# Ordering of the two-slot attention-output buffer between quantisation and the next bias add on the vector engine

A Trainium2 kernel in raw Bass, reviewed for correctness before it was run.

## The reference

~~~python
import numpy as np
import jax
import jax.numpy as jnp
def _softmax(x, axis=-1):
    return jax.nn.softmax(x, axis=axis)
def _gelu(x):
    return jax.nn.gelu(x, approximate=True)
def _silu(x):
    return jax.nn.silu(x)
def _sigmoid(x):
    return jax.nn.sigmoid(x)
def _layernorm(x, axis=-1, eps=1e-05):
    m = jnp.mean(x, axis=axis, keepdims=True)
    v = jnp.var(x, axis=axis, keepdims=True)
    return (x - m) / jnp.sqrt(v + eps)
def _scatter_add(tgt, idx, src, axis=0):
    return tgt.at[idx].add(src)
def _segment_sum(src, seg, n):
    return jax.ops.segment_sum(src, seg, n)
kernel_name = 'mk_sandwich_d1_jaxref_r2_b83cda'
def setup_inputs(seed: int=0):
    np.random.seed(seed)
    _w = jnp.asarray
    def _L0_attn_setup():
        import jax, jax.numpy as jnp
        import numpy as np
        B, T, D = (2, 1024, 512)
        H = 16
        DH = D // H
        EPS = 1e-06
        def _feature_map(x):
            return jax.nn.elu(x) + 1.0
        key = jax.random.key(seed)
        ks = jax.random.split(key, 9)
        s = 0.02
        return {'x': jax.random.normal(ks[0], (B, T, D), dtype=jnp.float32), 'Wq': jax.random.normal(ks[1], (D, D), dtype=jnp.float32) * s, 'bq': jnp.zeros((D,), dtype=jnp.float32), 'Wk': jax.random.normal(ks[2], (D, D), dtype=jnp.float32) * s, 'bk': jnp.zeros((D,), dtype=jnp.float32), 'Wv': jax.random.normal(ks[3], (D, D), dtype=jnp.float32) * s, 'bv': jnp.zeros((D,), dtype=jnp.float32), 'Wo': jax.random.normal(ks[4], (D, D), dtype=jnp.float32) * s, 'bo': jnp.zeros((D,), dtype=jnp.float32)}
    _L0_attn_in = _L0_attn_setup()
    def _L0_ffn_setup():
        import jax, jax.numpy as jnp
        import numpy as np
        BLOCK_SIZE = 32
        FP6_E2M3_MAX = 7.5
        def _build_fp6_e2m3_grid():
            vals = set()
            for bits in range(64):
                s = bits >> 5 & 1
                e = bits >> 3 & 3
                m = bits & 7
                v = m / 8.0 if e == 0 else (1.0 + m / 8.0) * 2.0 ** (e - 1)
                vals.add(-v if s else v)
            return np.array(sorted(vals), dtype=np.float32)
        _GRID = jnp.asarray(_build_fp6_e2m3_grid())
        def _nearest_on_grid(x, grid):
            idx = jnp.clip(jnp.searchsorted(grid, x), 0, grid.shape[0] - 1)
            idx_lo = jnp.maximum(idx - 1, 0)
            v_hi = grid[idx]
            v_lo = grid[idx_lo]
            return jnp.where(jnp.abs(x - v_lo) <= jnp.abs(x - v_hi), v_lo, v_hi)
        def _mx_quantize(t, eps=1e-30):
            rows, K = t.shape
            blocks = t.reshape(rows, K // BLOCK_SIZE, BLOCK_SIZE)
            scales = jnp.maximum(jnp.max(jnp.abs(blocks), axis=-1) / FP6_E2M3_MAX, eps)
            q = _nearest_on_grid(blocks / scales[..., None], _GRID)
            return (q, scales)
        key = jax.random.key(seed)
        k1, k2, k3 = jax.random.split(key, 3)
        x = jax.random.normal(k1, (8, 4096, 512), dtype=jnp.float32)
        weight = jax.random.normal(k2, (512, 512), dtype=jnp.float32) * 0.02
        bias = jax.random.normal(k3, (512,), dtype=jnp.float32) * 0.02
        return {'x': x, 'weight': weight, 'bias': bias}
    _L0_ffn_in = _L0_ffn_setup()
    _d = {'L0_attn_x': _L0_attn_in['x'], 'L0_attn_Wq': _L0_attn_in['Wq'], 'L0_attn_bq': _L0_attn_in['bq'], 'L0_attn_Wk': _L0_attn_in['Wk'], 'L0_attn_bk': _L0_attn_in['bk'], 'L0_attn_Wv': _L0_attn_in['Wv'], 'L0_attn_bv': _L0_attn_in['bv'], 'L0_attn_Wo': _L0_attn_in['Wo'], 'L0_attn_bo': _L0_attn_in['bo'], 'L0_ffn_weight': _L0_ffn_in['weight'], 'L0_ffn_bias': _L0_ffn_in['bias']}
    _x0 = _d['L0_attn_x']
    _d['L0_attn_x'] = jax.random.normal(jax.random.fold_in(jax.random.key(seed), 1), (4, 4096, 512), dtype=_x0.dtype)
    del _x0
    return _d
def reference(L0_attn_x, L0_attn_Wq, L0_attn_bq, L0_attn_Wk, L0_attn_bk, L0_attn_Wv, L0_attn_bv, L0_attn_Wo, L0_attn_bo, L0_ffn_weight, L0_ffn_bias):
    def _L0_attn_ref(x, Wq, bq, Wk, bk, Wv, bv, Wo, bo):
        import jax, jax.numpy as jnp
        import numpy as np
        B, T, D = (2, 1024, 512)
        H = 16
        DH = D // H
        EPS = 1e-06
        def _feature_map(x):
            return jax.nn.elu(x) + 1.0
        b, t, d = x.shape
        q = (x @ Wq.T + bq).reshape(b, t, H, DH).transpose(0, 2, 1, 3)
        k = (x @ Wk.T + bk).reshape(b, t, H, DH).transpose(0, 2, 1, 3)
        v = (x @ Wv.T + bv).reshape(b, t, H, DH).transpose(0, 2, 1, 3)
        q = _feature_map(q)
        k = _feature_map(k)
        kv = jnp.einsum('bhtd,bhte->bhtde', k, v)
        kv_cum = jnp.cumsum(kv, axis=2)
        numerator = jnp.einsum('bhtd,bhtde->bhte', q, kv_cum)
        k_cum = jnp.cumsum(k, axis=2)
        denominator = jnp.einsum('bhtd,bhtd->bht', q, k_cum)
        denominator = jnp.maximum(denominator, EPS)[..., None]
        out = numerator / denominator
        out = out.transpose(0, 2, 1, 3).reshape(b, t, d)
        return out @ Wo.T + bo
    def _L0_ffn_ref(x, weight, bias):
        import jax, jax.numpy as jnp
        import numpy as np
        BLOCK_SIZE = 32
        FP6_E2M3_MAX = 7.5
        def _build_fp6_e2m3_grid():
            vals = set()
            for bits in range(64):
                s = bits >> 5 & 1
                e = bits >> 3 & 3
                m = bits & 7
                v = m / 8.0 if e == 0 else (1.0 + m / 8.0) * 2.0 ** (e - 1)
                vals.add(-v if s else v)
            return np.array(sorted(vals), dtype=np.float32)
        _GRID = jnp.asarray(_build_fp6_e2m3_grid())
        def _nearest_on_grid(x, grid):
            idx = jnp.clip(jnp.searchsorted(grid, x), 0, grid.shape[0] - 1)
            idx_lo = jnp.maximum(idx - 1, 0)
            v_hi = grid[idx]
            v_lo = grid[idx_lo]
            return jnp.where(jnp.abs(x - v_lo) <= jnp.abs(x - v_hi), v_lo, v_hi)
        def _mx_quantize(t, eps=1e-30):
            rows, K = t.shape
            blocks = t.reshape(rows, K // BLOCK_SIZE, BLOCK_SIZE)
            scales = jnp.maximum(jnp.max(jnp.abs(blocks), axis=-1) / FP6_E2M3_MAX, eps)
            q = _nearest_on_grid(blocks / scales[..., None], _GRID)
            return (q, scales)
        batch_shape = x.shape[:-1]
        in_features = x.shape[-1]
        x2 = x.astype(jnp.float32).reshape(-1, in_features)
        w2 = weight.astype(jnp.float32)
        xq, xs = _mx_quantize(x2)
        wq, ws = _mx_quantize(w2)
        xd = (xq * xs[..., None]).reshape(x2.shape)
        wd = (wq * ws[..., None]).reshape(w2.shape)
        out = xd @ wd.T + bias
        return out.reshape(*batch_shape, -1)
    x = L0_attn_x
    x = x + _layernorm(_L0_attn_ref(_layernorm(x, axis=-1), L0_attn_Wq, L0_attn_bq, L0_attn_Wk, L0_attn_bk, L0_attn_Wv, L0_attn_bv, L0_attn_Wo, L0_attn_bo), axis=-1)
    x = x + _layernorm(_L0_ffn_ref(_layernorm(x, axis=-1), L0_ffn_weight, L0_ffn_bias), axis=-1)
    return x
_drawn_inputs = setup_inputs
def setup_inputs(seed=0):
    import zlib
    import numpy as np
    out = dict(_drawn_inputs(seed))
    spreads = {'L0_attn_bq': (0.0, 2.0),
     'L0_attn_bk': (0.0, 2.0),
     'L0_attn_bv': (0.0, 0.1),
     'L0_attn_bo': (0.0, 0.1)}
    factors = {'L0_attn_Wq': 22.352, 'L0_attn_Wk': 5.803}
    for name, (base, spread) in spreads.items():
        noise = np.random.default_rng([zlib.crc32(name.encode()), seed]).standard_normal(out[name].shape)
        drawn = base * np.exp(spread * noise) if base else spread * noise
        out[name] = jnp.asarray(drawn.astype(out[name].dtype))
    for name, factor in factors.items():
        out[name] = (out[name] * factor).astype(out[name].dtype)
    return out
~~~

## The kernel before

This version failed with a data race:

~~~text
RaceCondition: Single-core race (core 0)
WRITE(o_buf) without proper synchronization with prior op READ(o_buf) which is DVE instruction #113, but this WRITE is only synchronized with DVE instructions through #112.
Prior Instruction I-2951 : DVE TensorTensor out=[dt.float8e4@q8_set:[[2048, 128], [1, 512]]] in=[dt.float32@o_buf_set:[[1024, 128], [1, 512]], dt.float32@rxs_set:[[64, 128], [1, 16], [0, 32]]] op=AluOpType.mult  update:S[q8_set]++1
Current Instruction I-2955 : DVE TensorTensor wait:S[o_mm]>=3 out=[dt.float32@o_buf_set:[[1024, 128], [1, 512]]] in=[dt.float32@work0_set:[[512, 128], [1, 512]], dt.float32@bias_o_set:[[512, 128], [1, 512]]] op=AluOpType.add  update:S[o_biased]++1
~~~

Parts that the change does not touch are left out, as marked.

~~~python
from contextlib import ExitStack
import concourse.bass as bass
from concourse import mybir
F32 = mybir.dt.float32
F32R = mybir.dt.float32r
FP8 = mybir.dt.float8e4
ALU = mybir.AluOpType
ACT = mybir.ActivationFunctionType
AX_X = mybir.AxisListType.X
P = 128
NSEQ, LEN, D = 4, 4096, 512
HEADS, DH = 16, 32
G = D // P
HPG = P // DH
TILES = LEN // P
ROWS = NSEQ * P
BLOCK = 32
NBLK = D // BLOCK
FP6_MAX = 7.5
MX_EPS = 1e-30
DEN_EPS = 1e-6
LN_EPS = 1e-5
FP8_SHIFT = 64.0
SEG = 4 + P
CARRY = 3
W0, W1, W2 = range(3)
BANK_ORDER = [
# ... lines 28 to 34 left out
BANK_OF = dict(BANK_ORDER)
STAGES = [stage for stage, _ in BANK_ORDER]
# ... lines 37 to 43 left out
def build(nc, x, wq, wk, wv, wo, wf, bq, bk, bv, bo, bf, consts, out):
    ctx = ExitStack()
    with ctx:
        def sb(name, shape, dt=F32):
            return ctx.enter_context(nc.sbuf_tensor(name, shape, dt))
        def ps(name, shape):
            return ctx.enter_context(nc.psum_tensor(name, shape, F32))
        def sem(name):
            return ctx.enter_context(nc.semaphore(name))
# ... lines 53 to 75 left out
        KT = sb("KT", [P, G, NSEQ, SEG])
        QT = sb("QT", [P, G, ROWS])
        V = sb("V", [P, NSEQ, D])
# ... lines 79 to 84 left out
        A = sb("A", [P, HPG, G, P])
        S = sb("S", [P, NSEQ, G, DH])
# ... lines 87 to 101 left out
        F_PLACE = [0, 1, 0, 2]
# ... lines 103 to 182 left out
        rxs_set = sem("rxs_set")
        q8_set = sem("q8_set")
        xdT_set = sem("xdT_set")
        f_biased = sem("f_biased")
# ... lines 187 to 192 left out
        STAGE = {"k": V[:], "q": QT[:], "v": past_att[:].rearrange("p b j t -> p b (j t)"),
                 "o": kc[:].rearrange("p g b t -> p (g b t)")[:, 0:G * D].rearrange("p (g d) -> p g d", g=G)}
        W_DRAM = {"k": wk, "q": wq, "v": wv, "o": wo}
        W_ORDER = "kqov"
        N_SMALL = 7
# ... lines 198 to 587 left out
                        act.wait_ge(xd_tr, count(i - 1, b))
                        nc.scalar.copy(xdT_hi[b % 2], by_group(bank(("xd", b))[:])).then_inc(xdT_hi_set, 1)
                def f_norm(b):
                    if prev:
                        norm(i - 1, "f", b, f_out[b], f_out[b]).then_inc(f_normed, 1)
                k(0)
                if first:
                    high("q")
                if prev:
                    o_norm(i - 1, 2)
                    r_norm(i - 1, 1)
                xd_hi(0)
                k(1)
                if first:
                    high("o")
                if prev:
                    o_norm(i - 1, 3)
                k(2)
                if prev:
                    r_norm(i - 1, 2)
                k(3)
                if first:
                    high("v")
                xd_hi(1)
                if prev:
                    r_norm(i - 1, 3)
                f_norm(0)
                q(0)
                q(1)
                xd_hi(2)
                if first:
                    wf_high(0)
                    wf_high(1)
                f_norm(1)
                q(2)
                q(3)
                if first:
                    wf_high(2)
                    wf_high(3)
                    selectors()
                xd_hi(3)
                if nxt:
                    x_norm(i + 1, 0)
                kn(0)
                f_norm(2)
                for j in range(HPG):
                    past(j)
                seed(0)
                f_norm(3)
                if nxt:
                    x_hi(i + 1, 0)
                    x_norm(i + 1, 1)
                o_hi(0)
                kn(1)
                seed(1)
                if nxt:
                    x_hi(i + 1, 1)
                    x_norm(i + 1, 2)
                o_hi(1)
                kn(2)
                if cur:
                    o_norm(i, 0)
                seed(2)
                if nxt:
                    x_hi(i + 1, 2)
                    x_norm(i + 1, 3)
                o_hi(2)
                kn(3)
                if cur:
                    r_norm(i, 0)
                seed(3)
                if nxt:
                    x_hi(i + 1, 3)
                if cur:
                    o_norm(i, 1)
                o_hi(3)
                state()
            for b in range(NSEQ):
                x_norm(0, b)
                x_hi(0, b)
                if b == 1:
                    high("k")
            act.wait_ge(minus_set, 1)
            turn(0, False, True, True)
            with act.Fori(1, TILES - 1) as i:
                turn(i, True, True, True)
            turn(TILES - 1, True, True, False)
            turn(TILES, True, False, False)
        @block.vector
        def _(dve):
            def low(m):
                dve.wait_ge(w_hi_set, 1 + W_ORDER.index(m))
                nc.vector.tensor_tensor(w_lo[m][:], STAGE[m], w_hi[m][:].bitcast(F32),
                                        ALU.subtract).then_inc(w_lo_set, 1)
                dve.wait_ge(w_lo_set, 1 + W_ORDER.index(m))
            def wf_low(g):
                dve.wait_ge(wf_hi_set, 1 + g)
                nc.vector.tensor_tensor(w_lo["f"][:, g, :], wf_bank[g % 2][:], w_hi["f"][:, g, :].bitcast(F32),
                                        ALU.subtract).then_inc(wf_lo_set, 1)
            def quantise_wf():
                dve.wait_ge(wf_loaded, 16)
                wf_blocks = A[:].rearrange("p j g t -> p (j g t)").rearrange("p (n k) -> p n k", k=BLOCK)
                w8 = q8[:].rearrange("p b d -> p (b d)").rearrange("p (n k) -> p n k", k=BLOCK)
                wide = [P, G * NBLK, BLOCK]
                nc.vector.tensor_reduce(w_amax[:], wf_blocks, AX_X, ALU.max,
                                        apply_absolute_value=True).then_inc(wf_quantised, 1)
                dve.wait_ge(wf_quantised, 1)
                ws = xs[:].rearrange("p b n -> p (b n)")
                rws = rxs[:].rearrange("p b n -> p (b n)")
                nc.vector.tensor_scalar(ws, w_amax[:], FP8_SHIFT / FP6_MAX, FP8_SHIFT * MX_EPS,
                                        ALU.mult, ALU.max).then_inc(wf_quantised, 1)
                dve.wait_ge(wf_quantised, 2)
                nc.vector.reciprocal(rws, ws).then_inc(wf_quantised, 1)
                dve.wait_ge(wf_quantised, 3)
                nc.vector.tensor_tensor(w8, wf_blocks, rws.unsqueeze(2).to_broadcast(wide), ALU.mult,
                                        saturate=False).then_inc(w8_set, 1)
                dve.wait_ge(w8_set, 1)
                nc.vector.tensor_tensor(wf_blocks, w8, ws.unsqueeze(2).to_broadcast(wide),
                                        ALU.mult).then_inc(wf_quantised, 1)
            def stats(tile, n, b, src):
                nc.vector.bn_stats(bn[n][:, b, :], src).then_inc(seen[n], 1)
                wait_apart(dve, seen[n], count(tile, b))
                nc.vector.bn_aggr(mv[n][:, b, :], bn[n][:, b, :]).then_inc(joined[n], 1)
                dve.wait_ge(joined[n], count(tile, b))
                nc.vector.tensor_scalar(ve[n][:, b:b + 1], mv[n][:, b, 1:2], LN_EPS, None,
                                        ALU.add).then_inc(var_set[n], 1)
            def x_stats(tile, b):
                dve.wait_ge(x_in_loaded[b], 16 * count(tile, 0, 1))
                stats(tile, "x", b, x_in[:, b, :])
            def x_lo(tile, b):
                dve.wait_ge(xT_hi_set, count(tile, b))
                cols = slice(b * P, (b + 1) * P)
                nc.vector.tensor_tensor(xT_lo[:, :, cols], by_group(bank(("x", b))[:]),
                                        xT_hi[:, :, cols].bitcast(F32), ALU.subtract).then_inc(xT_set, 1)
            def turn(i, prev, cur, nxt):
                first = isinstance(i, int) and i == 0
                def phi(dst, g, bias_plus_1, exp_done, done):
                    dve.wait_ge(exp_done, count(i, g))
                    nc.vector.scalar_tensor_tensor(dst, by_seq(score_bank[g][:].rearrange("p g t -> p (g t)")),
                                                   bias_plus_1[:, g:g + 1], by_seq(exp_t[:, g % 2, :]),
                                                   ALU.add, ALU.max).then_inc(done, 1)
                def phi_k(g):
                    if cur:
                        phi(tokens(KT, g), g, bias_k_plus_1, k_exp, k_set)
                def phi_q(g):
                    if cur:
                        phi(by_seq(QT[:, g, :]), g, bias_q_plus_1, q_exp, q_set)
                def scan(g):
                    if cur:
                        dve.wait_ge(k_set, count(i, g))
                        if first and g == 0:
                            dve.wait_ge(carry_zeroed, 1)
                            dve.wait_ge(seq_set, 2)
                        nc.vector.tensor_tensor_scan(kc[:, g, :, :].rearrange("p b t -> p (b t)"),
                                                     in_seq[:].rearrange("p b t -> p (b t)"),
                                                     KT[:, g, :, :].rearrange("p b t -> p (b t)"),
                                                     0.0, ALU.mult, ALU.add).then_inc(scanned, 1)
                        dve.wait_ge(scanned, count(i, g))
                        nc.vector.tensor_copy(KT[:, g, :, CARRY], kc[:, g, :, SEG - 1]).then_inc(kc_set, 1)
                def product(g):
                    if cur:
                        dve.wait_ge(q_set, count(i, g))
                        dve.wait_ge(kc_set, count(i, g))
                        kcq(nc.vector, g).then_inc(kcq_set[1], 1)
                def v_bias(b):
                    if cur:
                        dve.wait_ge(v_mm, count(i, b))
                        nc.vector.tensor_tensor(V[:, b, :], bank(("v", b))[:], bias_v[:], ALU.add).then_inc(v_set, 1)
                def invert():
                    if cur:
                        dve.wait_ge(den_mm, count(i, 0, 1))
                        nc.vector.tensor_scalar(den[:], bank(("den", 0))[:, 0:P], DEN_EPS, None,
                                                ALU.max).then_inc(den_clamped, 1)
                        dve.wait_ge(den_clamped, count(i, 0, 1))
                        nc.vector.reciprocal(rinv[:], den[:]).then_inc(den_inverted, 1)
                        dve.wait_ge(den_inverted, count(i, 0, 1))
                        nc.vector.tensor_copy(rinv_hi[:], rinv[:]).then_inc(rden_hi_set, 1)
                        dve.wait_ge(rden_hi_set, count(i, 0, 1))
                        nc.vector.scalar_tensor_tensor(rden[:], rinv_hi[:].bitcast(F32), minus_low[:, 0:1], rinv[:],
                                                       ALU.mult, ALU.add).then_inc(rden_set, 1)
                def divide(b):
                    if cur:
                        dve.wait_ge(bc_mm, count(i, b))
                        cols = slice(b * P, (b + 1) * P)
                        nc.vector.tensor_tensor(QT[:, :, cols], score_bank[b][:], QT[:, :, cols],
                                                ALU.mult).then_inc(qn_set, 1)
                def mask(b):
                    if cur:
                        for j in range(HPG):
                            dve.wait_ge(score_mm, count(i, b * HPG + j, 16))
                            nc.vector.tensor_tensor(A[:, j, :, :], score_bank[j][:],
                                                    causal[:].unsqueeze(1).to_broadcast([P, G, P]),
                                                    ALU.mult).then_inc(a_set, 1)
                def o_lo(b):
                    if cur:
                        dve.wait_ge(oT_hi_set, count(i, b))
                        nc.vector.tensor_tensor(oT_lo[:], by_group(bank(("att", b))[:]), oT_hi[:].bitcast(F32),
                                                ALU.subtract).then_inc(oT_set, 1)
                def o_bias(tile, b):
                    dve.wait_ge(o_mm, count(tile, b))
                    nc.vector.tensor_tensor(o_buf[:, b % 2, :], bank(("o", b))[:], bias_o[:],
                                            ALU.add).then_inc(o_biased, 1)
                    dve.wait_ge(o_biased, count(tile, b))
                    stats(tile, "o", b, o_buf[:, b % 2, :])
                def r_stats(tile, b):
                    dve.wait_ge(r_set, count(tile, b))
                    stats(tile, "r", b, x_res[:, b, :])
                def quantise(tile, b):
                    z = o_buf[:, b % 2, :]
                    zb = z.rearrange("p (n k) -> p n k", k=BLOCK)
                    dve.wait_ge(r_normed, count(tile, b))
                    nc.vector.tensor_reduce(amax[:, b, :], zb, AX_X, ALU.max,
                                            apply_absolute_value=True).then_inc(amax_set, 1)
                    dve.wait_ge(amax_set, count(tile, b))
                    nc.vector.tensor_scalar(xs[:, b, :], amax[:, b, :], FP8_SHIFT / FP6_MAX, FP8_SHIFT * MX_EPS,
                                            ALU.mult, ALU.max).then_inc(xs_set, 1)
                    dve.wait_ge(xs_set, count(tile, b))
                    nc.vector.reciprocal(rxs[:, b, :], xs[:, b, :]).then_inc(rxs_set, 1)
                    wait_apart(dve, rxs_set, count(tile, b))
                    nc.vector.tensor_tensor(q8[:, b, :].rearrange("p (n k) -> p n k", k=BLOCK), zb,
                                            rxs[:, b, :].unsqueeze(2).to_broadcast([P, NBLK, BLOCK]),
                                            ALU.mult, saturate=False).then_inc(q8_set, 1)
                def xd_lo(b):
                    if prev:
                        dve.wait_ge(xdT_hi_set, count(i - 1, b))
                        nc.vector.tensor_tensor(xdT_lo[b % 2], by_group(bank(("xd", b))[:]),
                                                xdT_hi[b % 2].bitcast(F32), ALU.subtract).then_inc(xdT_set, 1)
                def f_bias(b):
                    if prev:
                        dve.wait_ge(f_mm, count(i - 1, b))
                        if b < 3:
                            stores = (i - 1) * F_PLACE.count(F_PLACE[b]) + b // 2
                            dve.wait_ge(f_place_free[F_PLACE[b]], 16 * (1 + stores))
                        nc.vector.tensor_tensor(f_out[b], bank(("f", b))[:], bias_f[:], ALU.add).then_inc(f_biased, 1)
                def f_stats(b):
                    if prev:
                        dve.wait_ge(f_biased, count(i - 1, b))
                        stats(i - 1, "f", b, f_out[b])
                phi_k(0)
                if first:
                    low("q")
                if prev:
                    o_bias(i - 1, 3)
                xd_lo(0)
                if prev:
                    quantise(i - 1, 1)
                phi_k(1)
                if first:
                    low("o")
                if prev:
                    r_stats(i - 1, 2)
                scan(0)
                phi_k(2)
                if first:
                    quantise_wf()
                if prev:
                    r_stats(i - 1, 3)
                f_bias(0)
                f_stats(0)
                scan(1)
                if prev:
                    quantise(i - 1, 2)
                phi_k(3)
                xd_lo(1)
                scan(2)
                if prev:
                    quantise(i - 1, 3)
                phi_q(0)
                scan(3)
                if nxt:
                    x_stats(i + 1, 0)
                phi_q(1)
                f_bias(1)
                f_stats(1)
                xd_lo(2)
                if first:
                    wf_low(0)
                    wf_low(1)
                    low("v")
                if nxt:
                    x_stats(i + 1, 1)
                phi_q(2)
                product(2)
                if nxt:
                    x_stats(i + 1, 2)
                phi_q(3)
                product(3)
                if first:
                    wf_low(2)
                    wf_low(3)
                    dve.wait_ge(small_loaded, 16 * N_SMALL)
                f_bias(2)
                xd_lo(3)
                v_bias(0)
                invert()
                f_stats(2)
                f_bias(3)
                for b in range(NSEQ):
                    divide(b)
                f_stats(3)
                v_bias(1)
                if nxt:
                    x_stats(i + 1, 3)
                v_bias(2)
                mask(0)
                v_bias(3)
                if nxt:
                    x_lo(i + 1, 0)
                o_lo(0)
                mask(1)
                if cur:
                    o_bias(i, 0)
                if nxt:
                    x_lo(i + 1, 1)
                o_lo(1)
                mask(2)
                if cur:
                    r_stats(i, 0)
                    o_bias(i, 1)
                if nxt:
                    x_lo(i + 1, 2)
                o_lo(2)
                mask(3)
                if nxt:
                    x_lo(i + 1, 3)
                if cur:
                    quantise(i, 0)
                o_lo(3)
                if cur:
                    o_bias(i, 2)
                    r_stats(i, 1)
            for b in range(NSEQ):
                x_stats(0, b)
            x_lo(0, 0)
            x_lo(0, 1)
            dve.wait_ge(qk_bias_loaded, 16 * 2)
            nc.vector.tensor_scalar(bias_q_plus_1[:], bias_q[:], 1.0, None, ALU.add)
            nc.vector.tensor_scalar(bias_k_plus_1[:], bias_k[:], 1.0, None, ALU.add)
            nc.vector.tensor_scalar(minus_bias_q[:], bias_q[:], -1.0, None, ALU.mult)
            nc.vector.tensor_scalar(minus_bias_k[:], bias_k[:], -1.0, None, ALU.mult).then_inc(minus_set, 1)
            low("k")
            x_lo(0, 2)
            x_lo(0, 3)
            turn(0, False, True, True)
            with dve.Fori(1, TILES - 1) as i:
                turn(i, True, True, True)
            turn(TILES - 1, True, True, False)
            turn(TILES, True, False, False)
        @block.gpsimd
        def _(pool):
            def rstd(tile, n, b):
                pool.wait_ge(var_set[n], count(tile, b))
                nc.gpsimd.tensor_tensor(rs[n][:, b:b + 1], ve[n][:, b:b + 1], minus_half[:],
                                        ALU.pow).then_inc(rs_set[n], 1)
                wait_apart(pool, rs_set[n], count(tile, b))
                nc.gpsimd.tensor_scalar(shift[n][:, b:b + 1], mv[n][:, b, 0:1], rs[n][:, b:b + 1], -1.0,
                                        ALU.mult, ALU.mult).then_inc(rstd_set[n], 1)
            def turn(i, prev, cur, nxt):
                def residual(tile, b):
                    pool.wait_ge(x_res_loaded[b], 16 * count(tile, 0, 1))
                    pool.wait_ge(o_normed, count(tile, b))
                    nc.gpsimd.tensor_tensor(x_res[:, b, :], x_res[:, b, :], o_buf[:, b % 2, :],
                                            ALU.add).then_inc(r_set, 1)
                def dequantise(tile, b):
                    if b > 0:
                        pool.wait_ge(xd_tr, count(tile, b - 1))
                    else:
                        pool.wait_ge(f_place_free[2], 16 * (tile + 1))
                    wait_apart(pool, q8_set, count(tile, b))
                    nc.gpsimd.tensor_tensor(xd[:].rearrange("p (n k) -> p n k", k=BLOCK),
                                            q8[:, b, :].rearrange("p (n k) -> p n k", k=BLOCK),
                                            xs[:, b, :].unsqueeze(2).to_broadcast([P, NBLK, BLOCK]),
                                            ALU.mult).then_inc(xd_set, 1)
                def product(g):
                    if cur:
                        pool.wait_ge(kc_set, count(i, g))
                        pool.wait_ge(q_set, count(i, g))
                        kcq(nc.gpsimd, g).then_inc(kcq_set[0], 1)
                def output(b):
                    if prev:
                        pool.wait_ge(f_normed, count(i - 1, b))
                        nc.gpsimd.tensor_tensor(f_out[b], f_out[b], x_res[:, b, :],
                                                ALU.add).then_inc(out_set, 1)
                if prev:
                    residual(i - 1, 2)
                    rstd(i - 1, "o", 3)
                    dequantise(i - 1, 1)
                    rstd(i - 1, "r", 2)
                    residual(i - 1, 3)
                    rstd(i - 1, "r", 3)
                    rstd(i - 1, "f", 0)
                    dequantise(i - 1, 2)
                output(0)
                if prev:
                    dequantise(i - 1, 3)
                product(0)
                if nxt:
                    rstd(i + 1, "x", 0)
                product(1)
                if prev:
                    rstd(i - 1, "f", 1)
# ... lines 989 to 1040 left out
def kernel(L0_attn_x, L0_attn_Wq, L0_attn_bq, L0_attn_Wk, L0_attn_bk, L0_attn_Wv, L0_attn_bv,
# ... lines 1042 to 1063 left out
    args = [nc.dram_tensor(f"in_{n}", a.shape, F32, kind="ExternalInput").ap() for n, a in arrays.items()]
    out = nc.dram_tensor("out", (NSEQ, LEN, D), F32, kind="ExternalOutput").ap()
# ... lines 1066 to 1069 left out
~~~

## The change

The two slots of `o_buf` are shared: the bias add of sequence b fills slot `b % 2`, the normalised residual is later placed there, and `quantise` reads it into `q8`. The change makes the bias add of sequences 2 and 3 wait on `q8_set` for sequence b-2, so the vector engine overwrites a slot only after the quantising multiply that reads it has completed. Sequences 0 and 1 keep relying on the chain through `dequantise`, the transposes and `xd_lo` of the previous tile.

~~~diff
--- before.py
+++ after.py
@@ -784,8 +784,10 @@
                         nc.vector.tensor_tensor(oT_lo[:], by_group(bank(("att", b))[:]), oT_hi[:].bitcast(F32),
                                                 ALU.subtract).then_inc(oT_set, 1)
                 def o_bias(tile, b):
                     dve.wait_ge(o_mm, count(tile, b))
+                    if b >= 2:
+                        dve.wait_ge(q8_set, count(tile, b - 2))
                     nc.vector.tensor_tensor(o_buf[:, b % 2, :], bank(("o", b))[:], bias_o[:],
                                             ALU.add).then_inc(o_biased, 1)
                     dve.wait_ge(o_biased, count(tile, b))
                     stats(tile, "o", b, o_buf[:, b % 2, :])
~~~

## The check

The check is the build for the chip, then a run in the instruction-level simulator with its race detector on. The run must end, and the outputs must be finite and agree with the reference within bounds. The ways it can end:

A. it passes
B. a data race: two accesses to the same memory (SBUF, PSUM or DRAM) that nothing orders, a PSUM bank conflict among them
C. a semaphore race: a wait that different increments can meet, or an increment or clear that is not ordered with a wait and can change what the wait sees
D. deadlock or hang: instructions wait on each other for ever, whether the build finds the cycle, the simulator stops, or the run times out
E. NaN or inf turns up in an output or on the way
F. wrong values: finite, but they differ from the reference by more than the check allows
G. a read of memory that was never written or still holds another tile's data, or an access out of bounds
H. the build refuses the kernel: no space, an operand or instruction that the hardware rules do not allow, or a check of the builder such as low-precision accumulation
I. the chip stops the program with an error

## The review, before the run

**Counts.** The old report shows `wait:S[o_mm]>=3` for tile 0, sequence 2. So `count(tile, b)` is 4·tile + b + 1. In the code shown, only the last multiply in `quantise` increments `q8_set`, once per (tile, b). `quantise_wf` uses `w8_set` and `wf_quantised`, so it adds nothing to it.

**The reported pair, `o_bias(0, 2)` against `quantise(0, 0)`.** At the end of `turn(0)` the vector order is `quantise(i, 0)`, `o_lo(3)`, `o_bias(i, 2)`. The new wait is `q8_set >= count(0, 0)` = 1, and the producer comes earlier in the same stream. The wait can be met and it orders the write after DVE #113. The other readers and writers of slot 0 are covered:
- The `amax` reduction is waited for through `amax_set`.
- The ACT write of the normalised residual is waited for through `r_normed`.
- The Pool read in `residual` precedes `r_set`, which `r_stats` waits for, and `r_norm` follows from that.

**Sequences 0 and 1.** `o_bias(i, 0)` follows `xd_lo(2)`, and `o_bias(i, 1)` follows `xd_lo(3)`. Each `xd_lo(b)` waits for `xdT_hi_set`, which follows `xd_tr`, `xd_set` and Pool's wait on `q8_set`. These are ordered without the new wait.

**Sequence 3, the least trusted place.** `o_bias(tile, 3)` is not issued in its own turn. It is issued in the next one, and the vector stream there reads:
- `phi_k(0)`
- `o_bias(i - 1, 3)`
- `xd_lo(0)`
- `quantise(i - 1, 1)`

The new line makes `o_bias(i - 1, 3)` wait for `q8_set >= count(i - 1, 1)`. Only `quantise(i - 1, 1)` brings the semaphore to that value, and it stands later in the same in-order stream.

With numbers, on the first trip of `dve.Fori(1, TILES - 1)`, i = 1:
- `quantise(0, 0)` in `turn(0)` has left `q8_set` at 1.
- `o_bias(0, 3)` needs `count(0, 1)` = 2.
- The second increment comes from `quantise(0, 1)`, which the vector engine reaches only after passing this wait.

The vector engine therefore waits on itself. Pool then blocks in `rstd(0, "o", 3)`, or earlier, because `var_set["o"]` never advances. ACT blocks at `o_norm(0, 3)` at the latest, and the tensor engine and DMA queues drain behind them. No other engine in the code shown increments `q8_set`.

**What the wait exposes.** Slot 1 still holds, or is about to receive, the normalised residual of sequence 1 when `o_bias(i - 1, 3)` is issued. That write before `quantise(i - 1, 1)` was already a wrong order for a two-slot buffer. The row length of 1024 floats in the old report confirms two slots of 512. The dependency the wait asks for is real, but the order of calls contradicts it. `quantise(i - 1, 1)` would have to precede `o_bias(i - 1, 3)`, or the buffer would need more slots.

**Could something else fail first?** Between `o_bias(0, 2)` and the stuck wait, the vector engine runs `stats` for "o" 2, `r_stats(0, 1)` and `phi_k(0)` of turn 1.
- The statistics follow the same pattern as those of earlier sequences, which already ran.
- `phi_k(0)` rewrites `KT` group 0. `scan` waited for `scanned`, and the `mask` calls waited for every `score_mm`. Other tensor reads of `KT` should be behind ACT's `kn` calls, which precede `k(0)`.
- ACT's `r_norm(0, 1)` follows `residual` through `r_set` and the `r` statistics.
- Pool's `dequantise(0, 0)` writes `xd`, which appears to share a place with `f_out`. It is guarded by `f_place_free[2]`, but part of that code is not shown, so a small chance of a race remains.

**Shapes, dtypes, numerics.** The edit changes no operand and uses a supported wait form, so a build refusal is unlikely. Outputs are never completed, so values do not matter.

A 2%, B 7%, C 1%, D 87%, E 0.5%, F 1%, G 0.5%, H 0.5%, I 0.5%.

Forecast: D

## The result

The version deadlocked.

~~~text
DeadlockException: Deadlock detected!
simulate(): machine quiescent with 44 timeline(s) still parked — deadlock:
  core 0 I-2437: parked on SemWait { wait: SyncWait { sync_type: semaphore, id: 198, ant_name: Some("rstd_set_o"), wait_mode: sem_ge_reg, wait_value: None, wait_reg: Some("Activation_tmp_2430") }, receive_overhead_ns: 8 }
  core 0 I-2439: parked on DeviceAcquire { device: Engine { engine: Activation, component: WAIT_STAGE }, role: OTHER, parts: DeviceParts { mask: 65535, mode: 0 } }
  core 0 I-2992: parked on SemWait { wait: SyncWait { sync_type: semaphore, id: 190, ant_name: Some("q8_set"), wait_mode: sem_ge_reg, wait_value: None, wait_reg: Some("DVE_tmp_2989") }, receive_overhead_ns: 7 }
  core 0 I-2994: parked on DeviceAcquire { device: Engine { engine: DVE, component: WAIT_STAGE }, role: OTHER, parts: DeviceParts { mask: 65535, mode: 0 } }
  core 0 I-2996: parked on DeviceAcquire { device: Engine { engine: DVE, component: WAIT_STAGE }, role: OTHER, parts: DeviceParts { mask: 65535, mode: 0 } }
  core 0 I-3807: parked on SemWait { wait: SyncWait { sync_type: semaphore, id: 170, ant_name: Some("var_set_o"), wait_mode: sem_ge_reg, wait_value: None, wait_reg: Some("Pool_tmp_3804") }, receive_overhead_ns: 35 }
  core 0 I-3809: parked on DeviceAcquire { device: Engine { engine: Pool, component: WAIT_STAGE }, role: OTHER, parts: DeviceParts { mask: 65535, mode: 0 } }
  core 0 I-4138: parked on SemWait { wait: SyncWait { sync_type: semaphore, id: 205, ant_name: Some("out_set"), wait_mode: sem_ge_reg, wait_value: None, wait_reg: Some("SP_tmp_137") }, receive_overhead_ns: 0 }
  core 0 I-916: parked on DeviceAcquire { device: Engine { engine: PE, component: WAIT_STAGE }, role: OTHER, parts: DeviceParts { mask: 65535, mode: 0 } }
  core 0 I-916: parked on SemWait { wait: SyncWait { sync_type: semaphore, id: 191, ant_name: Some("xdT_set"), wait_mode: sem_ge_reg, wait_value: None, wait_reg: Some("PE_tmp_883") }, receive_overhead_ns: 29 }
  core 0 I-917: parked on DeviceAcquire { device: Engine { engine: PE, component: WAIT_STAGE }, role: OTHER, parts: DeviceParts { mask: 65535, mode: 0 } }
  core 0 I-918: parked on DeviceAcquire { device: Engine { engine: PE, component: WAIT_STAGE }, role: OTHER, parts: DeviceParts { mask: 65535, mode: 0 } }
  core 0 I-919: parked on DeviceAcquire { device: Engine { engine: PE, component: WAIT_STAGE }, role: OTHER, parts: DeviceParts { mask: 65535, mode: 0 } }
  core 0 I-920: parked on DeviceAcquire { device: Engine { engine: PE, component: WAIT_STAGE }, role: OTHER, parts: DeviceParts { mask: 65535, mode: 0 } }
[cut]
~~~

## The repair

A later version passed the same check. Against the failing version:

~~~diff
--- before.py
+++ after.py
@@ -588,20 +588,20 @@
                         act.wait_ge(xd_tr, count(i - 1, b))
                         nc.scalar.copy(xdT_hi[b % 2], by_group(bank(("xd", b))[:])).then_inc(xdT_hi_set, 1)
                 def f_norm(b):
                     if prev:
                         norm(i - 1, "f", b, f_out[b], f_out[b]).then_inc(f_normed, 1)
                 k(0)
                 if first:
                     high("q")
                 if prev:
+                    r_norm(i - 1, 1)
                     o_norm(i - 1, 2)
-                    r_norm(i - 1, 1)
                 xd_hi(0)
                 k(1)
                 if first:
                     high("o")
                 if prev:
                     o_norm(i - 1, 3)
                 k(2)
                 if prev:
                     r_norm(i - 1, 2)
@@ -823,22 +823,22 @@
                         nc.vector.tensor_tensor(f_out[b], bank(("f", b))[:], bias_f[:], ALU.add).then_inc(f_biased, 1)
                 def f_stats(b):
                     if prev:
                         dve.wait_ge(f_biased, count(i - 1, b))
                         stats(i - 1, "f", b, f_out[b])
                 phi_k(0)
                 if first:
                     low("q")
                 if prev:
+                    quantise(i - 1, 1)
+                xd_lo(0)
+                if prev:
                     o_bias(i - 1, 3)
-                xd_lo(0)
-                if prev:
-                    quantise(i - 1, 1)
                 phi_k(1)
                 if first:
                     low("o")
                 if prev:
                     r_stats(i - 1, 2)
                 scan(0)
                 phi_k(2)
                 if first:
                     quantise_wf()
~~~

## Which parts matter

Each of these was run through the same check:

- only the part of the repair at lines 597 to 598 (from `o_norm(i - 1, 2)`) of the failing version: deadlocked, as before
- only the part of the repair at lines 832 to 835 (from `o_bias(i - 1, 3)`) of the failing version: passed the check

## Why

**The fault.** The change adds `dve.wait_ge(q8_set, count(tile, b - 2))` to `o_bias` for `b >= 2`. `o_bias` is called with b = 2 and with b = 3, and the calls sit differently against the increment they wait for.

- **b = 2:** at the end of `turn`, `quantise(i, 0)` comes first, then `o_lo(3)`, then `o_bias(i, 2)`. The increment precedes the wait, so the wait can be met.
- **b = 3:** near the start of the next `turn`, the vector stream is `phi_k(0)`, `o_bias(i - 1, 3)`, `xd_lo(0)`, `quantise(i - 1, 1)`. The waiter comes first and the holder later, in the same stream.

In the code shown, only the last multiply of `quantise` increments `q8_set`. At the first trip of the vector loop (i = 1), only `quantise(0, 0)` has run, so the semaphore stands at 1. `o_bias(0, 3)` asks for `count(0, 1)`, which is 2. Only `quantise(0, 1)` can supply that, and the engine reaches it only after this wait.

**The tool's list.** I-2992 is the vector engine parked on `q8_set`, the root. I-2994 and I-2996 hold `DeviceAcquire` lines for the same engine. The other engines follow:

- **Pool** (I-3807, `var_set_o`): fits `rstd(i - 1, "o", 3)`, whose variance comes from the `stats` call inside the stuck `o_bias`.
- **ACT** (I-2437, `rstd_set_o`): fits `o_norm(i - 1, 3)`, which needs that Pool result. `residual(i - 1, 2)` precedes Pool's wait and itself waits on `o_normed`, so `o_norm(i - 1, 2)` should already be done.
- **PE** (I-916, `xdT_set`): this semaphore is incremented by `xd_lo`, and `xd_lo(0)` is queued behind the stuck wait.
- **SP** (`out_set`): it waits for outputs at the end of this chain.

**Why the order was already wrong.** `o_bias(i - 1, 3)` writes slot `3 % 2` = 1. `quantise(i - 1, 1)` reads slot 1. The old order puts the overwrite of the slot before its reader, and no wait can make that order right. The earlier version stopped on the b = 2 pair, so its run did not reach this one. The new wait states the true dependency against a contrary order of calls.

**The repair.** The vector part puts `quantise(i - 1, 1)` first, then `xd_lo(0)`, then `o_bias(i - 1, 3)`. The increment now precedes the wait, and slot 1 is read before it is rewritten. That part alone passed the check. It is a cure: the wait stays in place and the data order becomes the right one.

It opens no new cycle. `quantise(i - 1, 1)` waits for `r_normed`. On ACT, `r_norm(i - 1, 1)` stands behind `o_norm(i - 1, 2)`. The vector work that those two need (`o_bias(i, 2)` and `r_stats(i, 1)`) is issued at the end of the previous turn.

The ACT swap of `r_norm(i - 1, 1)` and `o_norm(i - 1, 2)` alone deadlocked as before. The vector engine waits on itself, so ACT's order cannot release it. The swap is not needed to pass.

**Not settled.** Whether moving `xd_lo(0)` ahead of `o_bias(i - 1, 3)` matters is not run; the self-wait needs only `quantise` first. The vector reorder without the new wait is not run, nor is the old order with the wait limited to b = 2. The tool prints neither the trip nor the wait values. The register-held wait value fits a wait inside the loop, and the trip rests on the count above.

## On a chip

The same wait would hang a chip, because the only increment that meets it lies behind it in the same engine's stream. The Trainium skill, page "PSUM — Partial Sum Buffer", calls the VectorE queue strict FIFO, and its page "Debugging Trainium Hangs" lists unsatisfiable semaphore waits as a cause of kernel hangs. No chip run is shown.

## The review in hindsight

The review was right. The deciding step was to follow the new line to every call of `o_bias`, not only to the reported pair. For b = 2 it found the increment earlier in the stream. For b = 3 it listed the calls of the next `turn` in order and found that "Only `quantise(i - 1, 1)` brings the semaphore to that value, and it stands later in the same in-order stream." The count, 1 present against 2 needed, closed it.

Its forecast for the other engines also fits the tool's list: Pool on `var_set_o` in `rstd(0, "o", 3)`, and ACT at `o_norm(0, 3)`. It further said that `quantise(i - 1, 1)` "would have to precede `o_bias(i - 1, 3)`", which is the part of the repair that passed alone.

Its side claims, that sequences 0 and 1 are ordered without the new wait and that nothing fails earlier, are consistent with the runs. No real flaw shows.

## What to carry to other kernels

When a wait is added inside a helper to close one reported race, list every call of the helper and find, for each, where the matching increment stands in the engine's stream. If the waiter comes, on the same engine, before the only increment that can bring the semaphore to the awaited value, the result is a deadlock whatever the other engines do. Such a wait can show that the calls themselves are in the wrong order for a reused slot. One cure is then to move the reader ahead of the writer and keep the wait; the waits of the moved call have to be traced again in the new order.
